# A change to a kernel

A Trainium2 kernel in Tile for eight cores. Each change is traced through the code before it is run; then its result is given, and at the end why.

## The inputs

From the reference program:

~~~python
kernel_name = 'mk_seq_preln_d1_jaxref_r8_1265df'
~~~

The reference program's inputs, by name, type and shape, before any split over the cores:

~~~text
L0_attn_normalized_resid_pre: bfloat16 [16, 512, 128]
L0_attn_Qs: bfloat16 [16, 128, 64]
L0_attn_Qbs: bfloat16 [16, 64]
L0_attn_Ks: bfloat16 [16, 128, 64]
L0_attn_Kbs: bfloat16 [16, 64]
L0_attn_Vs: bfloat16 [16, 128, 64]
L0_attn_Vbs: bfloat16 [16, 64]
L0_attn_O: bfloat16 [16, 64, 128]
L0_attn_Ob: bfloat16 [128]
L0_ffn_w_gate: bfloat16 [352, 128]
L0_ffn_w_up: bfloat16 [352, 128]
L0_ffn_w_down: bfloat16 [128, 352]
~~~

## The kernel

This version passes the check below.

~~~python
import contextlib
import concourse.bass as bass
from concourse import mybir
from concourse.masks import make_identity
ALU = mybir.AluOpType
ACTF = mybir.ActivationFunctionType
X = mybir.AxisListType.X
BF = mybir.dt.bfloat16
F32 = mybir.dt.float32
F16 = mybir.dt.float16
FR = mybir.dt.float32r
I32 = mybir.dt.int32
H, D, K = 16, 128, 64
NB, S = 2, 512
I = 352
TWO22 = float(2 ** 22)
def input_shard_spec():
    return {"L0_attn_normalized_resid_pre": (("core_a", "core_b", "hbm"), None, None)}
def kernel(tc, ins, outs):
    nc = tc.nc
    x = ins["L0_attn_normalized_resid_pre"]
    Wq, Wk, Wv, O = (ins["L0_attn_" + n] for n in ("Qs", "Ks", "Vs", "O"))
    bq, bk, bv, ob = (ins["L0_attn_" + n] for n in ("Qbs", "Kbs", "Vbs", "Ob"))
    wg, wu, wd = (ins["L0_ffn_" + n] for n in ("w_gate", "w_up", "w_down"))
    out = outs[0]
    with contextlib.ExitStack() as es:
        cst = es.enter_context(tc.tile_pool(name="cst", bufs=1))
        wk1 = es.enter_context(tc.tile_pool(name="wk1", bufs=1))
        wk2 = es.enter_context(tc.tile_pool(name="wk2", bufs=2))
        psS = es.enter_context(tc.tile_pool(name="psS", bufs=2, space=bass.MemoryType.PSUM))
        psZ = es.enter_context(tc.tile_pool(name="psZ", bufs=2, space=bass.MemoryType.PSUM))
        psM = es.enter_context(tc.tile_pool(name="psM", bufs=2, space=bass.MemoryType.PSUM))
        x_sb = cst.tile([128, NB, 4, D], BF, name="x_sb")
        wq_sb = wk1.tile([128, H, K], BF, name="wq_sb")
        wk_sb = wk1.tile([128, H, K], BF, name="wk_sb", tag="wk_sb")
        wv_sb = wk1.tile([128, H, K], BF, name="wv_sb", tag="wv_sb")
        o_sb = cst.tile([128, 8, D], BF, name="o_sb")
        nc.sync.dma_start(out=x_sb[:, 0], in_=x[0].rearrange("(t p) d -> p t d", p=128))
        bqk_sb = cst.tile([24, D], BF, name="bqk_sb")
        for g in range(2):
            hs = slice(8 * g, 8 * g + 8)
            nc.scalar.dma_start(out=wq_sb[:, hs], in_=Wq[hs].rearrange("h d k -> d h k"))
            nc.sync.dma_start(out=wk_sb[:, hs], in_=Wk[hs].rearrange("h d k -> d h k"))
        for j, t in enumerate((bq, bk, bv)):
            nc.scalar.dma_start(out=bqk_sb[8 * j:8 * j + 8, :], in_=t[:, :].rearrange("(a h) k -> a (h k)", h=2))
        for g in range(2):
            hs = slice(8 * g, 8 * g + 8)
            nc.sync.dma_start(out=wv_sb[:, hs], in_=Wv[hs].rearrange("h d k -> d h k"))
        nc.sync.dma_start(out=x_sb[:, 1], in_=x[1].rearrange("(t p) d -> p t d", p=128))
        nc.scalar.dma_start(out=o_sb[:], in_=O[:, :, :].rearrange("(a h) k d -> (h k) a d", h=2))
        ob_sb = cst.tile([128, D], BF, name="ob_sb")
        nc.sync.dma_start(out=ob_sb[:], in_=ob[:].unsqueeze(0).to_broadcast([128, D]))
        wf = cst.tile([128, 1120], BF, name="wf")
        nc.vector.memset(wf[:, 0:768], 0.0)
        for j, w in ((0, wg), (1, wu)):
            nc.sync.dma_start(out=wf[:, 384 * j:384 * j + 256].rearrange("p (t d) -> p t d", t=2),
                              in_=w[0:256, :].rearrange("(t p) d -> p t d", p=128))
            nc.scalar.dma_start(out=wf[0:96, 384 * j + 256:384 * j + 384], in_=w[256:352, :])
        nc.sync.dma_start(out=wf[:, 768:1120], in_=wd[:, :])
        ident = cst.tile([128, 128], BF, name="ident")
        make_identity(nc, ident[:])
        identr = cst.tile([128, 128], FR, name="identr")
        nc.vector.tensor_copy(identr[:], ident[:])
        identh = cst.tile([128, 128], F16, name="identh")
        nc.gpsimd.tensor_copy(identh[:], ident[:])
        mhalf = cst.tile([128, 8], F32, name="mhalf")
        nc.gpsimd.memset(mhalf[:], -0.5)
        maskT = cst.tile([128, 4, 128], BF, name="maskT")
        nc.gpsimd.memset(maskT[:], 0.0)
        nc.gpsimd.affine_select(out=maskT[:], in_=maskT[:], compare_op=ALU.is_ge, fill=-1e30, base=0,
                                pattern=[[0, 4], [1, 128]], channel_multiplier=-1)
        vaug = cst.tile([128, NB * 4, H, 66], FR, name="vaug")
        ones = cst.tile([128, 256], BF, name="ones")
        nc.vector.memset(ones[:], 1.0)
        nc.gpsimd.tensor_copy(vaug[:, :, :, K:66].rearrange("p t h k -> p (t h) k"),
                              ones[:].rearrange("p (a k) -> p a k", k=2))
        def ln_stats(srcs, tag):
            n = len(srcs)
            st = wk2.tile([128, n, 6], F32, name="st" + tag, tag="st" + tag)
            mv = wk2.tile([128, n, 2], F32, name="mv" + tag, tag="mv" + tag)
            for i, s in enumerate(srcs):
                nc.vector.bn_stats(st[:, i], s)
            for i in range(n):
                nc.vector.bn_aggr(mv[:, i], st[:, i])
            ve = wk2.tile([128, n], F32, name="ve" + tag, tag="ve" + tag)
            nc.vector.tensor_scalar(ve[:], mv[:, :, 1], 1e-5, None, op0=ALU.add)
            rs = wk2.tile([128, n], F32, name="rs" + tag, tag="rs" + tag)
            nc.gpsimd.tensor_tensor(rs[:], ve[:], mhalf[:, 0:n], op=ALU.pow)
            return mv, rs
        xnT = cst.tile([128, NB, S], FR, name="xnT")
        def ln1(b):
            mv, rs = ln_stats([x_sb[:, b, t] for t in range(4)], "a")
            xn = wk1.tile([128, 4, D], FR, name="xn", tag="xn")
            for t in range(4):
                nc.vector.tensor_scalar(xn[:, t], x_sb[:, b, t], mv[:, t, 0:1], rs[:, t:t + 1],
                                        op0=ALU.subtract, op1=ALU.mult)
            pT = psM.tile([128, 4, 128], FR, name="pT", tag="m")
            for t in range(4):
                nc.tensor.transpose(pT[:, t], xn[:, t], identr[:])
            nc.scalar.copy(xnT[:, b].rearrange("p (t q) -> p t q", t=4), pT[:])
        wqr = cst.tile([128, H, K], FR, name="wqr")
        wkr = cst.tile([128, H, K], FR, name="wkr")
        wvr = cst.tile([128, H, K], FR, name="wvr")
        orr = cst.tile([128, 8, D], FR, name="orr")
        qTs = cst.tile([128, NB, 8, S], FR, name="qTs")
        kTs = cst.tile([128, NB, 8, S], FR, name="kTs")
        bqkT = cst.tile([128, 24], F32, name="bqkT")
        def qkproj(b, hp):
            for dst, w, o in ((qTs, wqr, 0), (kTs, wkr, 8)):
                pp = psM.tile([128, 512], F32, name="pp", tag="m")
                nc.tensor.matmul(pp[:], lhsT=w[:, 2 * hp:2 * hp + 2].rearrange("p h k -> p (h k)"), rhs=xnT[:, b],
                                 start=True, stop=True)
                if o == 0:
                    nc.vector.tensor_scalar(dst[:, b, hp], pp[:], bqkT[:, o + hp:o + hp + 1], None, op0=ALU.add)
                else:
                    nc.scalar.activation(dst[:, b, hp], pp[:], ACTF.Identity, bias=bqkT[:, o + hp:o + hp + 1])
        def vproj(b, t):
            for c in range(2):
                pv = psM.tile([128, 512], F32, name="pv", tag="m")
                nc.tensor.matmul(pv[:], lhsT=xnT[:, b, t * 128:(t + 1) * 128],
                                 rhs=wvr[:, 8 * c:8 * c + 8].rearrange("p h k -> p (h k)"), start=True, stop=True)
                dst = vaug[:, b * 4 + t, 8 * c:8 * c + 8, 0:K]
                if c == 0:
                    nc.vector.tensor_copy(dst, pv[:].rearrange("p (h k) -> p h k", k=K))
                else:
                    nc.scalar.copy(dst, pv[:].rearrange("p (h k) -> p h k", k=K))
        def pairs_per_slot(qb):
            return {0: 4, 1: 2, 2: 1, 3: 1}[qb]
        def slot_scores(b, qb, hps):
            W = (qb + 1) * 128
            n = len(hps)
            ps = psS.tile([128, 2, 512], F32, name="ps", tag="s")
            for i, hp in enumerate(hps):
                for kb in range(qb + 1):
                    o = i * W + kb * 128
                    for par in range(2):
                        pr = slice(64 * par, 64 * par + 64)
                        nc.tensor.matmul(ps[:, par, o:o + 128], lhsT=kTs[pr, b, hp, kb * 128:kb * 128 + 128],
                                         rhs=qTs[pr, b, hp, qb * 128:qb * 128 + 128],
                                         start=(i == 0 and kb == 0), stop=False, skip_group_check=True)
            for par in range(2):
                dst = ps[:, par, 0:n * W].rearrange("p (n w) -> p n w", n=n)[:, :, qb * 128:qb * 128 + 128]
                nc.tensor.matmul(dst, lhsT=ident[:], rhs=maskT[:, 0:n], start=False, stop=True, skip_group_check=True)
            P = wk2.tile([128, 2, 512], FR, name="P", tag="P")
            nc.scalar.activation(P[:, :, 0:n * W], ps[:, :, 0:n * W], ACTF.Exp, scale=0.125)
            return P
        zcur = {}
        rl_all = cst.tile([128, NB * 4, H], F32, name="rl_all")
        def slot_av(b, qb, hps, P, post):
            W = (qb + 1) * 128
            for i, hp in enumerate(hps):
                g, gi = divmod(hp, 3)
                npair = 3 if g < 2 else 2
                if gi == 0:
                    zcur[0] = psZ.tile([128, 6, 66], F32, name="pz", tag="z")
                pz = zcur[0]
                for par in range(2):
                    for kb in range(qb + 1):
                        o = i * W + kb * 128
                        nc.tensor.matmul(pz[:, gi * 2 + par], lhsT=P[:, par, o:o + 128],
                                         rhs=vaug[:, b * 4 + kb, 2 * hp + par], start=(kb == 0), stop=(kb == qb))
                if gi == npair - 1:
                    nh = 2 * npair
                    rl = rl_all[:, b * 4 + qb, 6 * g:6 * g + nh]
                    nc.vector.reciprocal(rl, pz[:, 0:nh, 64])
                    zn = wk2.tile([128, 6, K], FR, name="zn", tag="zn")
                    nc.vector.tensor_tensor(zn[:, 0:nh], pz[:, 0:nh, 0:K], rl.unsqueeze(2).to_broadcast([128, nh, K]),
                                            op=ALU.mult)
                    post(g, npair, zn)
        x2 = cst.tile([128, NB, 4, D], F32, name="x2")
        ybf = cst.tile([128, 8, D], BF, name="ybf")
        def make_post(b, qb, q):
            zT = wk2.tile([128, 8, 128], FR, name="zT", tag="zT")
            def post(g, npair, zn):
                def f():
                    pT = psM.tile([128, 3, 128], FR, name="pTz", tag="m")
                    for j in range(npair):
                        nc.tensor.transpose(pT[:, j], zn[:, 2 * j:2 * j + 2].rearrange("p h k -> p (h k)"), identr[:])
                    nc.scalar.copy(zT[:, 3 * g:3 * g + npair], pT[:, 0:npair])
                q.append(f)
                if g == 2:
                    def o():
                        po = psM.tile([128, 128], F32, name="po", tag="m")
                        for hp in range(8):
                            nc.tensor.matmul(po[:], lhsT=zT[:, hp], rhs=orr[:, hp], start=(hp == 0), stop=(hp == 7))
                        nc.vector.tensor_tensor(x2[:, b, qb], po[:], x2[:, b, qb], op=ALU.add)
                    q.append(o)
            return post
        def quant_steps(src, ncol, dst, tag, tie=1.0):
            nb = ncol // 16
            v = {}
            r3 = lambda ap: ap.rearrange("p (n j) -> p n j", j=16)
            def s1():
                am = wk2.tile([128, nb], F32, name="am" + tag, tag="am" + tag)
                nc.vector.tensor_reduce(am[:], r3(src), axis=X, op=ALU.max, apply_absolute_value=True)
                s22 = wk2.tile([128, nb], F32, name="s22" + tag, tag="s22" + tag)
                nc.vector.tensor_scalar(s22[:], am[:], 2.0 ** -22 / 6.0 / tie, 1e-12 * 2.0 ** -22, op0=ALU.mult, op1=ALU.max)
                iv = wk2.tile([128, nb], F32, name="iv" + tag, tag="iv" + tag)
                nc.vector.reciprocal(iv[:], s22[:])
                v["ns"] = wk2.tile([128, nb], F32, name="ns" + tag, tag="ns" + tag)
                nc.vector.tensor_scalar(v["ns"][:], am[:], -1.0 / 6.0, -1e-12, op0=ALU.mult, op1=ALU.min)
                v["Y"] = wk1.tile([128, ncol], F32, name="Y" + tag, tag="Y" + tag)
                nc.gpsimd.tensor_tensor(r3(v["Y"][:]), r3(src), iv[:].unsqueeze(2).to_broadcast([128, nb, 16]), op=ALU.mult)
            def s2():
                Y = v["Y"]
                y = wk1.tile([128, ncol], F32, name="y" + tag, tag="y" + tag)
                nc.scalar.mul(y[:], Y[:], 2.0 ** -22)
                nc.vector.tensor_scalar(Y[:].bitcast(I32), Y[:].bitcast(I32), 0x7FFFFFFF, None, op0=ALU.bitwise_and)
                nc.vector.scalar_tensor_tensor(y[:], Y[:], TWO22 + 2.0, y[:], op0=ALU.max, op1=ALU.add)
                r = wk1.tile([128, ncol], BF, name="r" + tag, tag="r" + tag)
                nc.vector.scalar_tensor_tensor(r[:], Y[:], TWO22 + 2.0, y[:], op0=ALU.max, op1=ALU.subtract)
                nc.gpsimd.tensor_tensor(r3(dst), r3(r[:]), v["ns"][:].unsqueeze(2).to_broadcast([128, nb, 16]), op=ALU.mult)
            return [s1, s2]
        wgT = cst.tile([128, 384], F16, name="wgT")
        wuT = cst.tile([128, 384], F16, name="wuT")
        wdT = cst.tile([128, 3, 128], F16, name="wdT")
        wfq = wk1.tile([128, 1120], F16, name="wfq", tag="wk_sb")
        def wprep_steps():
            def tr(j, dst):
                def f():
                    pw = psM.tile([128, 3, 128], F16, name="pw", tag="m")
                    for t in range(3):
                        n = 128 if (t < 2 or j < 2) else 96
                        nc.tensor.transpose(pw[0:n, t], wfq[:, 384 * j + 128 * t:384 * j + 128 * t + n], identh[:])
                    if j < 2:
                        nc.vector.tensor_copy(dst[:].rearrange("p (t q) -> p t q", t=3), pw[:])
                    else:
                        nc.vector.tensor_copy(dst[:, 0:2], pw[:, 0:2])
                        nc.vector.tensor_copy(dst[0:96, 2], pw[0:96, 2])
                return f
            out = []
            for c in range(2):
                sl = slice(560 * c, 560 * c + 560)
                out += quant_steps(wf[:, sl], 560, wfq[:, sl], "h", tie=1.0 - 2.0 ** -19)
            return out + [tr(0, wgT), tr(1, wuT), tr(2, wdT)]
        evs = [cst.tile([128, 8, n, D], BF, name="ev%d" % i) for i, n in enumerate((2, 2, 2, 1, 1))]
        def ffn_steps(u, blks, cc):
            n = len(blks)
            v = {}
            steps = []
            def f1():
                v["ln"] = ln_stats([x2[:, b, t] for b, t in blks], "f")
            def f2():
                mv, rs = v["ln"]
                for i, (b, t) in enumerate(blks):
                    nc.vector.tensor_scalar(xn2[:, i], x2[:, b, t], mv[:, i, 0:1], rs[:, i:i + 1],
                                            op0=ALU.subtract, op1=ALU.mult)
            xn2 = wk2.tile([128, n, D], F32, name="xn2", tag="xn2")
            xq = wk2.tile([128, n, D], F16, name="xq", tag="xq")
            steps += [f1, f2]
            steps += quant_steps(xn2[:].rearrange("p t d -> p (t d)"), n * D, xq[:].rearrange("p t d -> p (t d)"), "x")
            xqT = wk2.tile([128, n, 128], F16, name="xqT", tag="xqT")
            def f3():
                pT = psM.tile([128, n, 128], F16, name="pTx", tag="m")
                for i in range(n):
                    nc.tensor.transpose(pT[:, i], xq[:, i], identh[:])
                nc.scalar.copy(xqT[:], pT[:])
            steps.append(f3)
            h = wk1.tile([128, n, I], F32, name="h", tag="h")
            def f4(i):
                def f():
                    pg = psM.tile([128, 512], F32, name="pg", tag="m")
                    nc.tensor.matmul(pg[:, 0:I], lhsT=xqT[:, i], rhs=wgT[:, 0:I], start=True, stop=True)
                    pu = psM.tile([128, 512], F32, name="pu", tag="m")
                    nc.tensor.matmul(pu[:, 0:I], lhsT=xqT[:, i], rhs=wuT[:, 0:I], start=True, stop=True)
                    th = wk2.tile([128, I], F32, name="th", tag="th")
                    nc.scalar.activation(th[:], pg[:, 0:I], ACTF.Tanh, scale=0.5)
                    nc.vector.scalar_tensor_tensor(th[:], th[:], 1.0, pg[:, 0:I], op0=ALU.add, op1=ALU.mult)
                    nc.vector.scalar_tensor_tensor(h[:, i], th[:], 0.5, pu[:, 0:I], op0=ALU.mult, op1=ALU.mult)
                return f
            steps += [f4(i) for i in range(n)]
            hq = wk1.tile([128, n, I], F16, name="hq", tag="hq")
            steps += quant_steps(h[:].rearrange("p t i -> p (t i)"), n * I, hq[:].rearrange("p t i -> p (t i)"), "h")
            def f5(i):
                def f():
                    pT = psM.tile([128, 3, 128], F16, name="pTh", tag="m")
                    for c in range(3):
                        m = 128 if c < 2 else 96
                        nc.tensor.transpose(pT[0:m, c], hq[:, i, c * 128:c * 128 + m], identh[:])
                    hqT = wk2.tile([128, 3, 128], F16, name="hqT", tag="hqT")
                    nc.vector.tensor_copy(hqT[:, 0:2], pT[:, 0:2])
                    nc.vector.tensor_copy(hqT[0:96, 2], pT[0:96, 2])
                    v["hqT"] = hqT
                return f
            def f6(i):
                b, t = blks[i]
                def f():
                    hqT = v["hqT"]
                    po = psM.tile([128, 128], F32, name="pd", tag="m")
                    for c in range(3):
                        m = 128 if c < 2 else 96
                        nc.tensor.matmul(po[:], lhsT=hqT[0:m, c], rhs=wdT[0:m, c], start=(c == 0), stop=(c == 2))
                    nc.vector.tensor_tensor(ybf[:, base + i], po[:], x2[:, b, t], op=ALU.add)
                return f
            base = (0, 2, 4, 6, 7)[u]
            for i in range(n):
                steps += [f5(i), f6(i)]
            def f7():
                ev = evs[u]
                cc.remote_dma_broadcast_einops(ev[:].rearrange("p r t d -> p r (t d)"),
                                               ybf[:, base:base + n].rearrange("p t d -> p (t d)"),
                                               remote_sem=cc.sems[u], repeat="R p f -> S p R f")
                cc.wait_inc(cc.sems[u], 16, acquire=[ev[:]])
                for i, (b, t) in enumerate(blks):
                    eng = (nc.sync, nc.scalar)[i] if u == 4 else nc.sync
                    eng.dma_start(out=out[:, t * 128:t * 128 + 128, :].rearrange("(r b) p d -> b p r d", b=2)[b],
                                  in_=ev[:, :, i])
            steps.append(f7)
            return steps
        ln1(0)
        for g in range(2):
            hs = slice(8 * g, 8 * g + 8)
            nc.vector.tensor_copy(wqr[:, hs], wq_sb[:, hs])
            nc.gpsimd.tensor_copy(wkr[:, hs], wk_sb[:, hs])
        psb = psM.tile([128, 24], BF, name="psb", tag="m")
        nc.tensor.transpose(psb[:], bqk_sb[:], ident[0:24, 0:24])
        nc.vector.tensor_copy(bqkT[:], psb[:])
        nc.vector.tensor_copy(wvr[:, 0:8], wv_sb[:, 0:8])
        nc.gpsimd.tensor_copy(wvr[:, 8:16], wv_sb[:, 8:16])
        for hp in range(8):
            qkproj(0, hp)
            if hp == 3:
                ln1(1)
        vproj(0, 0)
        nc.gpsimd.tensor_copy(orr[:], o_sb[:])
        def cvec_step():
            pt = psM.tile([128, 128], F32, name="pt", tag="m")
            bvT = wk1.tile([128, 8, 128], BF, name="bvT", tag="wv_sb")
            nc.vector.tensor_copy(bvT[:], bqkT[:, 16:24].unsqueeze(2).to_broadcast([128, 8, 128]))
            for j in range(8):
                nc.tensor.matmul(pt[:], lhsT=bvT[:, j], rhs=o_sb[:, j], start=(j == 0), stop=(j == 7))
            cvec = cst.tile([128, D], F32, name="cvec")
            nc.vector.tensor_tensor(cvec[:], pt[:], ob_sb[:], op=ALU.add)
            nc.gpsimd.tensor_tensor(x2[:].rearrange("p b t d -> p (b t) d"), x_sb[:].rearrange("p b t d -> p (b t) d"),
                                    cvec[:].unsqueeze(1).to_broadcast([128, NB * 4, D]), op=ALU.add)
        blocks = [(0, 0), (0, 1), (1, 0), (1, 1), (0, 2), (1, 2), (0, 3), (1, 3)]
        with tc.collective(replica_groups=[list(range(8))], shared_outs=[e[:] for e in evs], sems=5) as cc:
            qa, qb_, qf = [], [], []
            qa += [lambda: vproj(0, 1), cvec_step]
            qa += [(lambda hp=hp: qkproj(1, hp)) for hp in range(8)]
            qa += [(lambda t=t: vproj(1, t)) for t in range(2)]
            qa += [lambda: vproj(0, 2), lambda: vproj(1, 2), lambda: vproj(0, 3), lambda: vproj(1, 3)]
            wp = wprep_steps()
            pend = []
            ffn_after = {1: (0, [(0, 0), (0, 1)]), 3: (1, [(1, 0), (1, 1)]), 5: (2, [(0, 2), (1, 2)]),
                         6: (3, [(0, 3)]), 7: (4, [(1, 3)])}
            need_a = {2: 12, 4: 16}
            na = len(qa)
            def run(q, k):
                for _ in range(min(k, len(q))):
                    q.pop(0)()
            prev = None
            for bi, (b, qb) in enumerate(blocks):
                if bi == 2:
                    run(qa, max(0, 12 - (na - len(qa))))
                if bi == 4:
                    run(qa, len(qa))
                post = make_post(b, qb, qb_)
                npp = pairs_per_slot(qb)
                for s in range(0, 8, npp):
                    hps = list(range(s, s + npp))
                    P = slot_scores(b, qb, hps)
                    if prev is not None:
                        slot_av(*prev)
                    prev = (b, qb, hps, P, post)
                    run(qa, 2 if bi < 2 else 1)
                    run(qb_, 1)
                    if bi >= 1:
                        run(wp, 1)
                    run(qf, 2)
                if bi - 1 in ffn_after:
                    pass
                slot_av(*prev)
                prev = None
                run(qb_, len(qb_))
                if bi in ffn_after:
                    u, blks = ffn_after[bi]
                    if u == 0:
                        run(wp, len(wp))
                    qf += ffn_steps(u, blks, cc)
            run(qf, len(qf))
~~~

## The check

Each version is built for the chip and then run in the instruction-level simulator with its race detector on. The run must end, and the outputs must be finite and agree with the reference within bounds. A version can fail by a data race, a semaphore race, a deadlock, NaN or inf, wrong values, a read of memory that it has not written, or a refusal by the build. The simulator fills memory that was never written with NaN and refuses most reads of bytes that still belong to an earlier tile. Tile gives a tile its slot at its first write; tiles of one tag take their slots in the order in which the code first writes them, while other ready work may be reordered; a deadlock over slots is found when the kernel is built.

## Change 1, to the kernel above

~~~diff
--- before.py
+++ after.py
@@ -35,28 +35,32 @@
         wk_sb = wk1.tile([128, H, K], BF, name="wk_sb", tag="wk_sb")
         wv_sb = wk1.tile([128, H, K], BF, name="wv_sb", tag="wv_sb")
         o_sb = cst.tile([128, 8, D], BF, name="o_sb")
+        ms = es.enter_context(tc.manual_schedule())
+        warm = cst.tile([128, 512], BF, name="warm")
+        nc.vector.memset(warm[:], 0.5)
+        bqk_sb = cst.tile([24, D], BF, name="bqk_sb")
+        ob_sb = cst.tile([128, D], BF, name="ob_sb")
+        wf = cst.tile([128, 1120], BF, name="wf")
+        nc.vector.memset(wf[:, 0:768], 0.0)
         nc.sync.dma_start(out=x_sb[:, 0], in_=x[0].rearrange("(t p) d -> p t d", p=128))
-        bqk_sb = cst.tile([24, D], BF, name="bqk_sb")
-        for g in range(2):
-            hs = slice(8 * g, 8 * g + 8)
-            nc.scalar.dma_start(out=wq_sb[:, hs], in_=Wq[hs].rearrange("h d k -> d h k"))
-            nc.sync.dma_start(out=wk_sb[:, hs], in_=Wk[hs].rearrange("h d k -> d h k"))
+        nc.scalar.dma_start(out=wq_sb[:], in_=Wq[:, :, :].rearrange("h d k -> d h k"))
+        nc.sync.dma_start(out=wk_sb[:], in_=Wk[:, :, :].rearrange("h d k -> d h k"))
         for j, t in enumerate((bq, bk, bv)):
             nc.scalar.dma_start(out=bqk_sb[8 * j:8 * j + 8, :], in_=t[:, :].rearrange("(a h) k -> a (h k)", h=2))
-        for g in range(2):
-            hs = slice(8 * g, 8 * g + 8)
-            nc.sync.dma_start(out=wv_sb[:, hs], in_=Wv[hs].rearrange("h d k -> d h k"))
+        nc.sync.dma_start(out=wv_sb[:], in_=Wv[:, :, :].rearrange("h d k -> d h k"))
         nc.sync.dma_start(out=x_sb[:, 1], in_=x[1].rearrange("(t p) d -> p t d", p=128))
-        nc.scalar.dma_start(out=o_sb[:], in_=O[:, :, :].rearrange("(a h) k d -> (h k) a d", h=2))
-        ob_sb = cst.tile([128, D], BF, name="ob_sb")
+        nc.sync.dma_start(out=o_sb[:], in_=O[:, :, :].rearrange("(a h) k d -> (h k) a d", h=2))
         nc.sync.dma_start(out=ob_sb[:], in_=ob[:].unsqueeze(0).to_broadcast([128, D]))
-        wf = cst.tile([128, 1120], BF, name="wf")
-        nc.vector.memset(wf[:, 0:768], 0.0)
         for j, w in ((0, wg), (1, wu)):
             nc.sync.dma_start(out=wf[:, 384 * j:384 * j + 256].rearrange("p (t d) -> p t d", t=2),
                               in_=w[0:256, :].rearrange("(t p) d -> p t d", p=128))
-            nc.scalar.dma_start(out=wf[0:96, 384 * j + 256:384 * j + 384], in_=w[256:352, :])
+            nc.sync.dma_start(out=wf[0:96, 384 * j + 256:384 * j + 384], in_=w[256:352, :])
         nc.sync.dma_start(out=wf[:, 768:1120], in_=wd[:, :])
+        dumy = cst.tile([128, 8], F32, name="dumy")
+        nc.scalar.activation(dumy[:], warm[:, 0:8], ACTF.Exp)
+        pw0 = psS.tile([128, 2, 512], F32, name="pw0", tag="s")
+        for i in range(12):
+            nc.tensor.matmul(pw0[:, i % 2], lhsT=warm[:, 0:128], rhs=warm[:], start=True, stop=True)
         ident = cst.tile([128, 128], BF, name="ident")
         make_identity(nc, ident[:])
         identr = cst.tile([128, 128], FR, name="identr")
@@ -72,8 +76,6 @@
         vaug = cst.tile([128, NB * 4, H, 66], FR, name="vaug")
         ones = cst.tile([128, 256], BF, name="ones")
         nc.vector.memset(ones[:], 1.0)
-        nc.gpsimd.tensor_copy(vaug[:, :, :, K:66].rearrange("p t h k -> p (t h) k"),
-                              ones[:].rearrange("p (a k) -> p a k", k=2))
         def ln_stats(srcs, tag):
             n = len(srcs)
             st = wk2.tile([128, n, 6], F32, name="st" + tag, tag="st" + tag)
@@ -88,12 +90,18 @@
             nc.gpsimd.tensor_tensor(rs[:], ve[:], mhalf[:, 0:n], op=ALU.pow)
             return mv, rs
         xnT = cst.tile([128, NB, S], FR, name="xnT")
-        def ln1(b):
-            mv, rs = ln_stats([x_sb[:, b, t] for t in range(4)], "a")
+        xns = {}
+        def ln1a(b):
+            xns[b] = ln_stats([x_sb[:, b, t] for t in range(4)], "a")
+        def ln1b(b):
+            mv, rs = xns[b]
             xn = wk1.tile([128, 4, D], FR, name="xn", tag="xn")
             for t in range(4):
                 nc.vector.tensor_scalar(xn[:, t], x_sb[:, b, t], mv[:, t, 0:1], rs[:, t:t + 1],
                                         op0=ALU.subtract, op1=ALU.mult)
+            xns[b] = xn
+        def ln1c(b):
+            xn = xns[b]
             pT = psM.tile([128, 4, 128], FR, name="pT", tag="m")
             for t in range(4):
                 nc.tensor.transpose(pT[:, t], xn[:, t], identr[:])
@@ -105,15 +113,18 @@
         qTs = cst.tile([128, NB, 8, S], FR, name="qTs")
         kTs = cst.tile([128, NB, 8, S], FR, name="kTs")
         bqkT = cst.tile([128, 24], F32, name="bqkT")
-        def qkproj(b, hp):
-            for dst, w, o in ((qTs, wqr, 0), (kTs, wkr, 8)):
-                pp = psM.tile([128, 512], F32, name="pp", tag="m")
-                nc.tensor.matmul(pp[:], lhsT=w[:, 2 * hp:2 * hp + 2].rearrange("p h k -> p (h k)"), rhs=xnT[:, b],
+        def qkproj(b, hp, big=False):
+            if big:
+                p2 = psS.tile([128, 2, 512], F32, name="p2", tag="s")
+                pq, pk = p2[:, 0], p2[:, 1]
+            else:
+                pq = psM.tile([128, 512], F32, name="pq", tag="m")[:]
+                pk = psM.tile([128, 512], F32, name="pk", tag="m")[:]
+            for pp, w in ((pq, wqr), (pk, wkr)):
+                nc.tensor.matmul(pp, lhsT=w[:, 2 * hp:2 * hp + 2].rearrange("p h k -> p (h k)"), rhs=xnT[:, b],
                                  start=True, stop=True)
-                if o == 0:
-                    nc.vector.tensor_scalar(dst[:, b, hp], pp[:], bqkT[:, o + hp:o + hp + 1], None, op0=ALU.add)
-                else:
-                    nc.scalar.activation(dst[:, b, hp], pp[:], ACTF.Identity, bias=bqkT[:, o + hp:o + hp + 1])
+            nc.vector.tensor_scalar(qTs[:, b, hp], pq, bqkT[:, hp:hp + 1], None, op0=ALU.add)
+            nc.scalar.activation(kTs[:, b, hp], pk, ACTF.Identity, bias=bqkT[:, 8 + hp:9 + hp])
         def vproj(b, t):
             for c in range(2):
                 pv = psM.tile([128, 512], F32, name="pv", tag="m")
@@ -126,7 +137,7 @@
                     nc.scalar.copy(dst, pv[:].rearrange("p (h k) -> p h k", k=K))
         def pairs_per_slot(qb):
             return {0: 4, 1: 2, 2: 1, 3: 1}[qb]
-        def slot_scores(b, qb, hps):
+        def scores_mm(b, qb, hps):
             W = (qb + 1) * 128
             n = len(hps)
             ps = psS.tile([128, 2, 512], F32, name="ps", tag="s")
@@ -141,6 +152,10 @@
             for par in range(2):
                 dst = ps[:, par, 0:n * W].rearrange("p (n w) -> p n w", n=n)[:, :, qb * 128:qb * 128 + 128]
                 nc.tensor.matmul(dst, lhsT=ident[:], rhs=maskT[:, 0:n], start=False, stop=True, skip_group_check=True)
+            return ps
+        def scores_exp(ps, qb, hps):
+            W = (qb + 1) * 128
+            n = len(hps)
             P = wk2.tile([128, 2, 512], FR, name="P", tag="P")
             nc.scalar.activation(P[:, :, 0:n * W], ps[:, :, 0:n * W], ACTF.Exp, scale=0.125)
             return P
@@ -307,22 +322,24 @@
                                   in_=ev[:, :, i])
             steps.append(f7)
             return steps
-        ln1(0)
-        for g in range(2):
-            hs = slice(8 * g, 8 * g + 8)
-            nc.vector.tensor_copy(wqr[:, hs], wq_sb[:, hs])
-            nc.gpsimd.tensor_copy(wkr[:, hs], wk_sb[:, hs])
+        ln1a(0)
+        nc.scalar.copy(wqr[:, 0:8], wq_sb[:, 0:8])
+        nc.scalar.copy(wqr[:, 8:16], wq_sb[:, 8:16])
+        ln1b(0)
         psb = psM.tile([128, 24], BF, name="psb", tag="m")
         nc.tensor.transpose(psb[:], bqk_sb[:], ident[0:24, 0:24])
+        nc.vector.tensor_copy(wkr[:, 0:8], wk_sb[:, 0:8])
         nc.vector.tensor_copy(bqkT[:], psb[:])
-        nc.vector.tensor_copy(wvr[:, 0:8], wv_sb[:, 0:8])
+        ln1c(0)
+        nc.gpsimd.tensor_copy(wkr[:, 8:16], wk_sb[:, 8:16])
         nc.gpsimd.tensor_copy(wvr[:, 8:16], wv_sb[:, 8:16])
+        nc.gpsimd.tensor_copy(wvr[:, 0:8], wv_sb[:, 0:8])
+        nc.gpsimd.tensor_copy(vaug[:, :, :, K:66].rearrange("p t h k -> p (t h) k"),
+                              ones[:].rearrange("p (a k) -> p a k", k=2))
+        nc.gpsimd.tensor_copy(orr[:], o_sb[:])
         for hp in range(8):
-            qkproj(0, hp)
-            if hp == 3:
-                ln1(1)
+            qkproj(0, hp, big=True)
         vproj(0, 0)
-        nc.gpsimd.tensor_copy(orr[:], o_sb[:])
         def cvec_step():
             pt = psM.tile([128, 128], F32, name="pt", tag="m")
             bvT = wk1.tile([128, 8, 128], BF, name="bvT", tag="wv_sb")
@@ -333,49 +350,72 @@
             nc.vector.tensor_tensor(cvec[:], pt[:], ob_sb[:], op=ALU.add)
             nc.gpsimd.tensor_tensor(x2[:].rearrange("p b t d -> p (b t) d"), x_sb[:].rearrange("p b t d -> p (b t) d"),
                                     cvec[:].unsqueeze(1).to_broadcast([128, NB * 4, D]), op=ALU.add)
-        blocks = [(0, 0), (0, 1), (1, 0), (1, 1), (0, 2), (1, 2), (0, 3), (1, 3)]
+        blocks = [(0, 0), (0, 1), (0, 2), (1, 0), (1, 1), (1, 2), (0, 3), (1, 3)]
+        units = {1: (0, [(0, 0), (0, 1)]), 3: (1, [(0, 2), (1, 0)]), 5: (2, [(1, 1), (1, 2)]),
+                 6: (3, [(0, 3)]), 7: (4, [(1, 3)])}
         with tc.collective(replica_groups=[list(range(8))], shared_outs=[e[:] for e in evs], sems=5) as cc:
-            qa, qb_, qf = [], [], []
-            qa += [lambda: vproj(0, 1), cvec_step]
-            qa += [(lambda hp=hp: qkproj(1, hp)) for hp in range(8)]
-            qa += [(lambda t=t: vproj(1, t)) for t in range(2)]
-            qa += [lambda: vproj(0, 2), lambda: vproj(1, 2), lambda: vproj(0, 3), lambda: vproj(1, 3)]
-            wp = wprep_steps()
-            pend = []
-            ffn_after = {1: (0, [(0, 0), (0, 1)]), 3: (1, [(1, 0), (1, 1)]), 5: (2, [(0, 2), (1, 2)]),
-                         6: (3, [(0, 3)]), 7: (4, [(1, 3)])}
-            need_a = {2: 12, 4: 16}
-            na = len(qa)
-            def run(q, k):
-                for _ in range(min(k, len(q))):
-                    q.pop(0)()
-            prev = None
+            zq = []
+            chA = [lambda: vproj(0, 1), cvec_step, lambda: ln1a(1), lambda: vproj(0, 2), lambda: ln1b(1), lambda: ln1c(1)]
+            chA += [(lambda hp=hp: qkproj(1, hp)) for hp in range(8)]
+            chA += [(lambda t=t: vproj(1, t)) for t in range(3)] + [lambda: vproj(0, 3), lambda: vproj(1, 3)]
+            chW = wprep_steps()
+            chF = []
+            slots = []
             for bi, (b, qb) in enumerate(blocks):
-                if bi == 2:
-                    run(qa, max(0, 12 - (na - len(qa))))
-                if bi == 4:
-                    run(qa, len(qa))
-                post = make_post(b, qb, qb_)
                 npp = pairs_per_slot(qb)
-                for s in range(0, 8, npp):
-                    hps = list(range(s, s + npp))
-                    P = slot_scores(b, qb, hps)
-                    if prev is not None:
-                        slot_av(*prev)
-                    prev = (b, qb, hps, P, post)
-                    run(qa, 2 if bi < 2 else 1)
-                    run(qb_, 1)
-                    if bi >= 1:
-                        run(wp, 1)
-                    run(qf, 2)
-                if bi - 1 in ffn_after:
-                    pass
-                slot_av(*prev)
-                prev = None
-                run(qb_, len(qb_))
-                if bi in ffn_after:
-                    u, blks = ffn_after[bi]
-                    if u == 0:
-                        run(wp, len(wp))
-                    qf += ffn_steps(u, blks, cc)
-            run(qf, len(qf))
+                for s0 in range(0, 8, npp):
+                    slots.append((bi, b, qb, list(range(s0, s0 + npp)), s0 + npp == 8))
+            posts = [make_post(b, qb, zq) for b, qb in blocks[:0]]
+            post_of = {}
+            done_ln1 = [False]
+            def fill(k):
+                for _ in range(k):
+                    progressed = False
+                    for ch in [chA, chW] + chF:
+                        if ch:
+                            ch.pop(0)()
+                            progressed = True
+                    if not progressed:
+                        break
+            def ensure_a(left):
+                while len(chA) > left:
+                    chA.pop(0)()
+            def after_block(bi):
+                if bi in units:
+                    u, blks = units[bi]
+                    chF.append(ffn_steps(u, blks, cc))
+            ns = len(slots)
+            PS = {}
+            PS[0] = scores_mm(*slots[0][1:4])
+            prevP = None
+            for s in range(ns + 1):
+                if s + 1 < ns:
+                    nbi, nb, nqb, nh, _ = slots[s + 1]
+                    if nbi == 1 and slots[s][0] == 0:
+                        pass
+                    if nbi == 3 and slots[s][0] == 2:
+                        ensure_a(5)
+                    PS[s + 1] = scores_mm(nb, nqb, nh)
+                if s < ns:
+                    P = scores_exp(PS.pop(s), slots[s][2], slots[s][3])
+                if s >= 1:
+                    bi, b, qb, hps, last = slots[s - 1]
+                    if bi not in post_of:
+                        post_of[bi] = make_post(b, qb, zq)
+                        need = {0: 17, 1: 17, 2: 15, 3: 4, 4: 3, 5: 2, 6: 1, 7: 0}[bi]
+                        ensure_a(need)
+                    slot_av(b, qb, hps, prevP, post_of[bi])
+                if s < ns:
+                    prevP = P
+                if zq:
+                    zq.pop(0)()
+                if s >= 1 and last:
+                    while zq:
+                        zq.pop(0)()
+                    after_block(bi)
+                    if bi == 1:
+                        while chW:
+                            chW.pop(0)()
+                fill(1)
+            while any(chF):
+                fill(1)
~~~

### Trace

1. Hunk by hunk.
 - Hunk 1: enters `tc.manual_schedule()`; adds `warm` [128,512] BF, `dumy` [128,8] F32 and `pw0` (psS, tag "s"); merges the wq/wk/wv loads; moves the `wf` memset up and two loads from scalar to sync.
 - Hunk 2: takes the ones-fill of `vaug[..., K:66]` out of the head.
 - Hunk 3: splits `ln1` into `ln1a`, `ln1b`, `ln1c`, joined by `xns`.
 - Hunk 4: `qkproj` takes both outputs from a psS tile (`big`) or from two psM tiles.
 - Hunks 5 and 6: `slot_scores` becomes `scores_mm` and `scores_exp`.
 - Hunk 7: reorders weight conversions, re-adds the ones-fill, and moves `orr`.
 - Hunk 8: new block order, new units, chains `chA`, `chW`, `chF`, queue `zq`, and a slot loop with scores one slot ahead.

2. Is there SBUF space? Growth is 1024 + 32 B, but the total is large, so it is added up with 32-byte rounding.
 - cst: x_sb 2048, o_sb 2048, bqk 256, ob 256, wf 2240, identities 1024, mhalf 32, maskT 1024, vaug 33792, ones 512, xnT 4096, wqr/wkr/wvr 12288, orr 4096, qTs+kTs 65536, bqkT 96, rl_all 512, x2 4096, ybf 2048, wgT/wuT/wdT 2304, evs 16384, cvec 512, warm+dumy 1056: 156256.
 - wk1: staging tags 2048+2240+2048, xn 2048, Yh+yh+rh 7040, Yx+yx+rx 2560, h 2816, hq 1408: 22208.
 - wk2, per buffer: P 4096, zn 1536, zT 4096, stats 352, quant scalars 1024, xn2/xq/xqT 2048, th 1408, hqT 768: 15328, twice 30656.
 - Total 209120. The Trainium skill's SBUF page leaves about 208 KiB, so about 3,700 B remain.

3. PSUM: psS is 2 tiles of 2 banks, psZ 2 banks, psM 2 banks, 8 in all. `pw0` and `p2` have the `ps` shape. `pw0[:, i % 2]` is 512 fp32, one bank. Nothing grows.

4. Are the new operands legal? The warm matmul reads BF from SBUF and writes fp32 PSUM. `dumy` reads `warm`, written by `nc.vector.memset(warm[:], 0.5)` just above. `nc.scalar.copy(wqr...)` is SBUF to SBUF. GpSimd copies touch SBUF only. All legal.

5. Manual schedule: does each read follow its write in program order? `wf` is zeroed in 0:768 before its loads. `ln1a(0)` reads `mhalf`, set earlier. `psb` is transposed with `ident` made earlier, and `bqkT` is copied before the first `qkproj`. `xnT[:,0]` comes from `ln1c(0)`. `wkr` and `wvr` are both fully converted before `qkproj` and `vproj(0, 0)`. The ones-fill precedes the first `slot_av`. No reader has moved above its writer in the head.

6. Could psS stall itself? Order is pw0, p2 ×8, ps0, ps1, and so on. `pw0` has no reader, so its last accessor is the twelfth matmul. Each `p2` is read by VectorE (bank 0) and ScalarE (bank 1) inside the same call. In the loop at s=0, ps1 is written before exp of ps0; two tiles are live in two slots. At s=1, ps2 needs ps0's slot, whose `scores_exp` was issued at s=0. At s=43 no further score is made. Every slot is freed by an earlier instruction.

7. Could P or psM cycle? P_s replaces P_{s-2}, read by `slot_av` in iteration s-1, before P_s is written. In psM, the small `qkproj` holds pq and pk, and `f4` holds pg and pu, two of two; their readers are in the same closure. `bvT` needs `wv_sb`, last read by earlier GpSimd copies; `wfq` needs `wk_sb`, likewise.

8. Does chA reach its counts? Length 6+8+3+2 = 19: 0 vproj(0,1), 1 cvec, 2 ln1a, 3 vproj(0,2), 4 ln1b, 5 ln1c, 6–13 qkproj(1,·), 14–16 vproj(1,0..2), 17 vproj(0,3), 18 vproj(1,3). Needs: 17 left means two done (vproj(0,1), cvec, before any `x2` use); 15 means vproj(0,2) done; 4 means vproj(1,0); 3, 2, 1, 0 match (1,1), (1,2), (0,3), (1,3). Score lookahead into block 3 happens at s=13 with `ensure_a(5)`, i.e. 14 done, through qkproj(1,7). Blocks 1 and 2 use b=0, already projected. Every count matches its block.

9. zn and zT. For qb=0: slot 0 closes group 0, and its `f` is popped at s=1; slot 1 closes groups 1 and 2, so zn#1 and zn#2 take two slots while zn#0 has been read. The queue is then drained because `last` is true. With qb≥1 at most one group closes per slot and one item is popped. `post_of` makes a new zT per block after the prior drain. `pz` spans slots in order: group 0 of (0,0) closes before group 1's tile is written.

10. FFN chains now run interleaved and share bufs=1 tags `h`, `hq`, `Yh`. A two-block unit has 14 steps: f1, f2, s1, s2, f3, f4×2, s1, s2, (f5,f6)×2, f7; a single has 11. Blocks take 2,4,8,2,4,8,8,8 slots, 44 in all. Unit starts: s = 6, 16, 28, 36, 44.
 - Units 0/1: unit 0 reads `hq` last at step 12, s=17; unit 1 writes `h` at s=21.
 - Units 1/2: unit 1 ends at s=29; unit 2 writes `Yx` at s=30.
 - Units 2/3: unit 2 reads `h` at s=35 and `hq` last at s=39; unit 3 writes `h` at s=41 and `hq` at s=43.
 - Units 3/4: unit 3's last `hq` read is s=44; unit 4's `h` write is five fills later.
 No earlier unit still has a read pending when the next takes a slot.

11. Does wprep collide with unit 0 on "h"? chW has 7 steps from s=0, and the `bi == 1` branch drains it before unit 0's first step. `wgT`, `wuT`, `wdT` precede `f4` and `f6`.

12. Units against `x2`: unit 1 is (0,2),(1,0), after block 3; unit 2 is (1,1),(1,2), after block 5; 3 and 4 follow blocks 6 and 7. `base` and the `ev` sizes 2,2,2,1,1 match. The (b,t) pairs cover all eight once.

13. Can the in-order waits deadlock between cores? In `f7` each core sends unit u before `cc.wait_inc(cc.sems[u], 16...)`, units finish in order 0 to 4 on every core, and each has its own semaphore. The insides of `cc` and of `manual_schedule` are not printed; no printed line closes a cycle.

14. PSUM collisions and accumulation: score groups keep one row half per bank with the same start flags. In `pz`, each region completes before the next region's start clears bits, and the matmuls slipped between go to other tiles. The PSUM page clears bits, not data, so finished regions stand.

15. Weighing: no fault followed to an end. The riskiest access is the bufs=1 `hq` and `h` reuse between units 2 and 3 under fixed order, closed by the eight-slot distance in `chF.append(ffn_steps(u, blks, cc))`. What remains is the unseen builder behaviour and about 3,700 B of space. Forecast: the version passes.

Verdict before the run: it passes the check (chance of passing: 80 in 100).

### Result

The version passed the check.

## Why change 1 passed

A near version read memory that it had not written, or went out of bounds:

~~~text
concourse.bass_interp.WorkerFailure: Worker process crashed during simulation: 1 (exit code 1), 2 (exit code 1), 3 (exit code 1), 4 (exit code 1), 5 (exit code 1), 6 (exit code 1), 7 (exit code 1), 8 (exit code 1)
Worker 1 raised RuntimeError: Attempt to read data for sbuf tensor x2_183 (id: 32) accessed memory that's uninitialized
(The other workers' errors are in this exception's `raised`, and on stderr.)
~~~

From that version to this one:

~~~diff
--- before.py
+++ after.py
@@ -356,5 +356,5 @@
         with tc.collective(replica_groups=[list(range(8))], shared_outs=[e[:] for e in evs], sems=5) as cc:
             zq = []
-            chA = [lambda: vproj(0, 1), lambda: ln1a(1), lambda: vproj(0, 2), lambda: ln1b(1), cvec_step, lambda: ln1c(1)]
+            chA = [lambda: vproj(0, 1), cvec_step, lambda: ln1a(1), lambda: vproj(0, 2), lambda: ln1b(1), lambda: ln1c(1)]
             chA += [(lambda hp=hp: qkproj(1, hp)) for hp in range(8)]
             chA += [(lambda t=t: vproj(1, t)) for t in range(3)] + [lambda: vproj(0, 3), lambda: vproj(1, 3)]
@@ -403,5 +403,5 @@
                     if bi not in post_of:
                         post_of[bi] = make_post(b, qb, zq)
-                        need = {0: 99, 1: 18, 2: 16, 3: 4, 4: 3, 5: 2, 6: 1, 7: 0}[bi]
+                        need = {0: 17, 1: 17, 2: 15, 3: 4, 4: 3, 5: 2, 6: 1, 7: 0}[bi]
                         ensure_a(need)
                     slot_av(b, qb, hps, prevP, post_of[bi])
~~~

The version holds because `cvec_step`, the only step that fills `x2`, runs before the first residual read. Block 0 has slots 0 and 1. Its closure `o`, which adds `po` to `x2[:, b, qb]`, is drained from `zq` at s=2, since `last` is true for slot 1.

Here `fill(1)` at s=0 takes `vproj(0, 1)` and leaves 18 of 19 steps. At s=1 `need` for block 0 is 17, so `ensure_a(17)` takes `cvec_step` before `slot_av`. The order in `chA` would do it alone: the fill at s=1 would take it, still before s=2.

The near version had `cvec_step` fifth in `chA` and `0: 99` in `need`, so `ensure_a` took nothing at block 0. Fills at s=0 and s=1 ran `vproj(0, 1)` and `ln1a(1)`; `cvec_step` was due only at s=4. The drain at s=2 therefore issued a read of `x2` before any write. The message names `x2_183` as uninitialized but not the reader; by the slot counts it is this add, since no other read of `x2` is issued before `cvec_step` at s=4.

The rule comes from the code and the message: the reading closure must be issued after the one that writes. The simulator refuses a VectorE read of unwritten SBUF bytes.

On a chip. No chip run of this version is shown, and a pass in the simulator leaves that open.

The trace in hindsight. The forecast was right. Step 8 decided it: "two done (vproj(0,1), cvec, before any `x2` use)" is the ordering the near version broke. It stated this without running the drain at s=2, and step 15 ranked the reuse of `hq` and `h` as riskier.

Recounted: 209120 bytes, 44 slots, 19 steps, unit starts 6, 16, 28, 36 and 44, and the tag distances of step 10 all hold. Step 14 is inexact on one point: the mask matmul that ends each score group contracts over all 128 rows in both banks, as it did in the kernel above.

Step 13 rested on the unprinted insides of `cc` and `manual_schedule`. The pass settles that doubt and the roughly 3,700 spare bytes for this build and the simulator only.

To carry over. When work is moved into chains popped one step per slot, find the slot at which the first consumer is drained, and check that the step writing its buffer is forced or popped by then.
